# Whole network (graph layer, edge attention, top-2 expert FFN) as one hand-synchronised five-engine kernel

A Trainium2 kernel in raw Bass, reviewed for correctness before it was run.

## The reference

~~~python
import numpy as np
import jax
import jax.numpy as jnp
def _softmax(x, axis=-1):
    return jax.nn.softmax(x, axis=axis)
def _gelu(x):
    return jax.nn.gelu(x, approximate=True)
def _silu(x):
    return jax.nn.silu(x)
def _sigmoid(x):
    return jax.nn.sigmoid(x)
def _layernorm(x, axis=-1, eps=1e-05):
    m = jnp.mean(x, axis=axis, keepdims=True)
    v = jnp.var(x, axis=axis, keepdims=True)
    return (x - m) / jnp.sqrt(v + eps)
def _scatter_add(tgt, idx, src, axis=0):
    return tgt.at[idx].add(src)
def _segment_sum(src, seg, n):
    return jax.ops.segment_sum(src, seg, n)
kernel_name = 'mk_adj_ffn_d1_adj_r2_227715'
def setup_inputs(seed: int=0):
    np.random.seed(seed)
    _w = jnp.asarray
    def _rec_inputs():
        import jax
        import jax.numpy as jnp
        _gk = jax.random.key(seed)
        x = -0.0002928 + 1 * jax.random.normal(jax.random.fold_in(_gk, 1), (32, 256, 128), jnp.float32)
        _a = jax.random.bernoulli(jax.random.fold_in(_gk, 2), 0.03125, (32, 256, 256))
        _a = jnp.logical_or(_a, jnp.swapaxes(_a, -1, -2))
        _a = jnp.logical_or(_a, jnp.eye(256, dtype=bool))
        _af = _a.astype(jnp.float32)
        _af = _af * jax.random.uniform(jax.random.fold_in(_gk, 3), (32, 256, 256), jnp.float32, 0.05, 1)
        adj = _af
        return (x, adj)
    x, adj = _rec_inputs()
    def _L0_gnn_setup():
        import jax, jax.numpy as jnp
        import numpy as np
        B, N, D, H = (8, 1024, 128, 512)
        RMS_EPS = 1e-06
        def _rmsnorm(h, w, eps=RMS_EPS):
            var = jnp.mean(jnp.square(h), axis=-1, keepdims=True)
            return h * jax.lax.rsqrt(var + eps) * w
        key = jax.random.key(seed)
        ks = jax.random.split(key, 5)
        x = jax.random.normal(ks[0], (B, N, D), dtype=jnp.float32)
        adjacency = jax.random.uniform(ks[1], (B, N, N), dtype=jnp.float32)
        epsilon = jnp.zeros((), dtype=jnp.float32)
        W1 = jax.random.normal(ks[2], (D, H), dtype=jnp.float32) * (1.0 / np.sqrt(D))
        b1 = jnp.zeros((H,), dtype=jnp.float32)
        rms_weight = jnp.ones((H,), dtype=jnp.float32)
        W2 = jax.random.normal(ks[3], (H, D), dtype=jnp.float32) * (1.0 / np.sqrt(H))
        b2 = jnp.zeros((D,), dtype=jnp.float32)
        return {'x': x, 'adjacency': adjacency, 'epsilon': epsilon, 'W1': W1, 'b1': b1, 'rms_weight': rms_weight, 'W2': W2, 'b2': b2}
    _L0_gnn_all = _L0_gnn_setup()
    _L0_gnn_in = {k: v for k, v in _L0_gnn_all.items() if k in ('epsilon', 'W1', 'b1', 'rms_weight', 'W2', 'b2')}
    del _L0_gnn_all
    def _L0_ffn_setup():
        import jax, jax.numpy as jnp
        import numpy as np
        B, N, D = (16, 2048, 128)
        NUM_EXPERTS, TOP_K, HEADS = (4, 2, 4)
        N_EDGES = 524288
        LN_EPS = 1e-05
        def _layernorm(x, g, b):
            mu = x.mean(-1, keepdims=True)
            var = ((x - mu) ** 2).mean(-1, keepdims=True)
            return (x - mu) * jax.lax.rsqrt(var + LN_EPS) * g + b
        def _forward(x, edge_index, W_gat, att_src, att_dst, b_gat, ln_gamma, ln_beta, W1, b1, W2, b2):
            Bc, Nc, Dc = x.shape
            M = Bc * Nc
            x_flat = x.reshape(M, Dc)
            h = (x_flat @ W_gat).reshape(M, HEADS, NUM_EXPERTS)
            loops = jnp.arange(M, dtype=edge_index.dtype)
            src = jnp.concatenate([edge_index[0], loops])
            dst = jnp.concatenate([edge_index[1], loops])
            a_src = (h * att_src).sum(-1)
            a_dst = (h * att_dst).sum(-1)
            e = jax.nn.leaky_relu(a_src[src] + a_dst[dst], negative_slope=0.2)
            e_max = jax.ops.segment_max(e, dst, num_segments=M)
            ee = jnp.exp(e - e_max[dst])
            denom = jax.ops.segment_sum(ee, dst, num_segments=M)
            alpha = ee / (denom[dst] + 1e-16)
            msg = h[src] * alpha[:, :, None]
            agg = jax.ops.segment_sum(msg, dst, num_segments=M).reshape(M, HEADS * NUM_EXPERTS) + b_gat
            scores = _layernorm(agg, ln_gamma, ln_beta).reshape(M, HEADS, NUM_EXPERTS).mean(1)
            scores = scores.reshape(Bc, Nc, NUM_EXPERTS)
            topk_s, topk_i = jax.lax.top_k(scores, TOP_K)
            w = jax.nn.softmax(topk_s, axis=-1)
            out = jnp.zeros_like(x)
            for ei in range(NUM_EXPERTS):
                g = jnp.where(topk_i == ei, w, 0.0).sum(-1)
                hh = jax.nn.gelu(x @ W1[ei] + b1[ei], approximate=False)
                out = out + g[..., None] * (hh @ W2[ei] + b2[ei])
            return out
        key = jax.random.key(seed)
        ks = jax.random.split(key, 8)
        s = 0.05
        return {'x': jax.random.normal(ks[0], (B, N, D), jnp.float32), 'W_gat': jax.random.normal(ks[1], (D, HEADS * NUM_EXPERTS), jnp.float32) * s, 'att_src': jax.random.normal(ks[2], (HEADS, NUM_EXPERTS), jnp.float32) * s, 'att_dst': jax.random.normal(ks[3], (HEADS, NUM_EXPERTS), jnp.float32) * s, 'b_gat': jnp.zeros((HEADS * NUM_EXPERTS,), jnp.float32), 'ln_gamma': jnp.ones((HEADS * NUM_EXPERTS,), jnp.float32), 'ln_beta': jnp.zeros((HEADS * NUM_EXPERTS,), jnp.float32), 'W1': jax.random.normal(ks[4], (NUM_EXPERTS, D, 2 * D), jnp.float32) * s, 'b1': jnp.zeros((NUM_EXPERTS, 2 * D), jnp.float32), 'W2': jax.random.normal(ks[5], (NUM_EXPERTS, 2 * D, D), jnp.float32) * s, 'b2': jnp.zeros((NUM_EXPERTS, D), jnp.float32), 'edge_index': jax.random.randint(ks[6], (2, N_EDGES), 0, B * N, jnp.int32)}
    _L0_ffn_all = _L0_ffn_setup()
    _L0_ffn_in = {k: v for k, v in _L0_ffn_all.items() if k in ('W_gat', 'att_src', 'att_dst', 'b_gat', 'ln_gamma', 'ln_beta', 'W1', 'b1', 'W2', 'b2', 'edge_index')}
    del _L0_ffn_all
    return {'x': x, 'adj': adj, 'L0_gnn_epsilon': _L0_gnn_in['epsilon'], 'L0_gnn_W1': _L0_gnn_in['W1'], 'L0_gnn_b1': _L0_gnn_in['b1'], 'L0_gnn_rms_weight': _L0_gnn_in['rms_weight'], 'L0_gnn_W2': _L0_gnn_in['W2'], 'L0_gnn_b2': _L0_gnn_in['b2'], 'L0_ffn_W_gat': _L0_ffn_in['W_gat'], 'L0_ffn_att_src': _L0_ffn_in['att_src'], 'L0_ffn_att_dst': _L0_ffn_in['att_dst'], 'L0_ffn_b_gat': _L0_ffn_in['b_gat'], 'L0_ffn_ln_gamma': _L0_ffn_in['ln_gamma'], 'L0_ffn_ln_beta': _L0_ffn_in['ln_beta'], 'L0_ffn_W1': _L0_ffn_in['W1'], 'L0_ffn_b1': _L0_ffn_in['b1'], 'L0_ffn_W2': _L0_ffn_in['W2'], 'L0_ffn_b2': _L0_ffn_in['b2'], 'L0_ffn_edge_index': _L0_ffn_in['edge_index']}
def reference(x, adj, L0_gnn_epsilon, L0_gnn_W1, L0_gnn_b1, L0_gnn_rms_weight, L0_gnn_W2, L0_gnn_b2, L0_ffn_W_gat, L0_ffn_att_src, L0_ffn_att_dst, L0_ffn_b_gat, L0_ffn_ln_gamma, L0_ffn_ln_beta, L0_ffn_W1, L0_ffn_b1, L0_ffn_W2, L0_ffn_b2, L0_ffn_edge_index):
    import jax
    import jax.numpy as jnp
    def _L0_gnn_ref(x, adjacency, epsilon, W1, b1, rms_weight, W2, b2):
        import jax, jax.numpy as jnp
        import numpy as np
        B, N, D, H = (8, 1024, 128, 512)
        RMS_EPS = 1e-06
        def _rmsnorm(h, w, eps=RMS_EPS):
            var = jnp.mean(jnp.square(h), axis=-1, keepdims=True)
            return h * jax.lax.rsqrt(var + eps) * w
        neighbor_sum = jnp.einsum('bnm,bmd->bnd', adjacency, x)
        agg = epsilon * x + neighbor_sum
        h = jnp.einsum('bnd,dh->bnh', agg, W1) + b1
        h = jax.nn.silu(_rmsnorm(h, rms_weight))
        out = jnp.einsum('bnh,hd->bnd', h, W2) + b2
        return out
    def _L0_ffn_ref(x, W_gat, att_src, att_dst, b_gat, ln_gamma, ln_beta, W1, b1, W2, b2, edge_index):
        import jax, jax.numpy as jnp
        import numpy as np
        B, N, D = (16, 2048, 128)
        NUM_EXPERTS, TOP_K, HEADS = (4, 2, 4)
        N_EDGES = 524288
        LN_EPS = 1e-05
        def _layernorm(x, g, b):
            mu = x.mean(-1, keepdims=True)
            var = ((x - mu) ** 2).mean(-1, keepdims=True)
            return (x - mu) * jax.lax.rsqrt(var + LN_EPS) * g + b
        def _forward(x, edge_index, W_gat, att_src, att_dst, b_gat, ln_gamma, ln_beta, W1, b1, W2, b2):
            Bc, Nc, Dc = x.shape
            M = Bc * Nc
            x_flat = x.reshape(M, Dc)
            h = (x_flat @ W_gat).reshape(M, HEADS, NUM_EXPERTS)
            loops = jnp.arange(M, dtype=edge_index.dtype)
            src = jnp.concatenate([edge_index[0], loops])
            dst = jnp.concatenate([edge_index[1], loops])
            a_src = (h * att_src).sum(-1)
            a_dst = (h * att_dst).sum(-1)
            e = jax.nn.leaky_relu(a_src[src] + a_dst[dst], negative_slope=0.2)
            e_max = jax.ops.segment_max(e, dst, num_segments=M)
            ee = jnp.exp(e - e_max[dst])
            denom = jax.ops.segment_sum(ee, dst, num_segments=M)
            alpha = ee / (denom[dst] + 1e-16)
            msg = h[src] * alpha[:, :, None]
            agg = jax.ops.segment_sum(msg, dst, num_segments=M).reshape(M, HEADS * NUM_EXPERTS) + b_gat
            scores = _layernorm(agg, ln_gamma, ln_beta).reshape(M, HEADS, NUM_EXPERTS).mean(1)
            scores = scores.reshape(Bc, Nc, NUM_EXPERTS)
            topk_s, topk_i = jax.lax.top_k(scores, TOP_K)
            w = jax.nn.softmax(topk_s, axis=-1)
            out = jnp.zeros_like(x)
            for ei in range(NUM_EXPERTS):
                g = jnp.where(topk_i == ei, w, 0.0).sum(-1)
                hh = jax.nn.gelu(x @ W1[ei] + b1[ei], approximate=False)
                out = out + g[..., None] * (hh @ W2[ei] + b2[ei])
            return out
        return _forward(x, edge_index, W_gat, att_src, att_dst, b_gat, ln_gamma, ln_beta, W1, b1, W2, b2)
    x = x + _L0_gnn_ref(_layernorm(x, axis=-1), adj, L0_gnn_epsilon, L0_gnn_W1, L0_gnn_b1, L0_gnn_rms_weight, L0_gnn_W2, L0_gnn_b2)
    x = x + _L0_ffn_ref(_layernorm(x, axis=-1), L0_ffn_W_gat, L0_ffn_att_src, L0_ffn_att_dst, L0_ffn_b_gat, L0_ffn_ln_gamma, L0_ffn_ln_beta, L0_ffn_W1, L0_ffn_b1, L0_ffn_W2, L0_ffn_b2, L0_ffn_edge_index)
    return x
_drawn_inputs = setup_inputs
def setup_inputs(seed=0):
    import zlib
    import numpy as np
    out = dict(_drawn_inputs(seed))
    spreads = {'L0_gnn_b1': (0.0, 0.1),
     'L0_gnn_rms_weight': (1.0, 0.2),
     'L0_gnn_b2': (0.0, 0.1),
     'L0_ffn_b_gat': (0.0, 0.1),
     'L0_ffn_ln_gamma': (1.0, 0.2),
     'L0_ffn_ln_beta': (0.0, 0.1),
     'L0_ffn_b1': (0.0, 0.1),
     'L0_ffn_b2': (0.0, 0.1)}
    factors = {'L0_ffn_att_src': 4.377, 'L0_ffn_att_dst': 5.727}
    for name, (base, spread) in spreads.items():
        noise = np.random.default_rng([zlib.crc32(name.encode()), seed]).standard_normal(out[name].shape)
        drawn = base * np.exp(spread * noise) if base else spread * noise
        out[name] = jnp.asarray(drawn.astype(out[name].dtype))
    for name, factor in factors.items():
        out[name] = (out[name] * factor).astype(out[name].dtype)
    return out
~~~

## The kernel

A first version; none has passed the check yet.

The kernel runs the whole block on one core. A software pipeline over 32 graphs performs layernorm, adjacency matmul, RMS-normed SiLU MLP, residual and second layernorm, and writes a table of attention terms to DRAM. Then 4160 tiles of 128 edges update a running max, denominator and weighted sum per destination node. Each tile gathers rows, combines equal destinations with an equality matrix, and scatters one leader row per destination. Finally the gates are computed for all nodes at once, and the four experts are evaluated densely and added to the residual held in SBUF.

~~~python
from contextlib import ExitStack
import concourse.bass as bass
from concourse import mybir
P = 128
GRAPHS, NODES, D = 32, 256, 128
H = 512
M = GRAPHS * NODES
TILES = M // P
EXPERTS, HEADS, F = 4, 4, 256
HK = HEADS * EXPERTS
EDGES = 524288
ECOLS = EDGES // P
ETILES = ECOLS + TILES
ROW = 2 * HEADS + HK
ACC = HEADS + HK
LN_EPS, RMS_EPS = 1e-5, 1e-6
LOW = -1e30
HC = H // P
FC = EXPERTS * F // P
GROUP = 512
GROUPS = M // GROUP
def build(nc, x, adj, eps, W1, b1, rms_w, W2, b2, W_gat, att_src, att_dst, b_gat, ln_g, ln_b,
          We1, be1, We2, be2, edges, out):
    fp32, i32 = mybir.dt.float32, mybir.dt.int32
    ALU, ACT, AX = mybir.AluOpType, mybir.ActivationFunctionType, mybir.AxisListType
    ctx = ExitStack()
    with ctx:
        def sb(name, shape, dt=fp32):
            return ctx.enter_context(nc.sbuf_tensor("sb_" + name, shape, dt))
        def pb(name, shape, dt=fp32):
            return ctx.enter_context(nc.psum_tensor("ps_" + name, shape, dt))
        def sem(name):
            return ctx.enter_context(nc.semaphore(name))
        table = nc.dram_tensor("table", [M + 1, ROW], fp32, kind="Internal").ap()
        state = nc.dram_tensor("state", [M + 1, ROW], fp32, kind="Internal").ap()
        ident = sb("ident", [P, P])
        ones = sb("ones", [P, P])
        lower = sb("lower", [P, P])
        epsI = sb("epsI", [P, 4 * P])
        eps_c = sb("eps_c", [P, 1])
        w1 = sb("w1", [P, H])
        b1_c = sb("b1_c", [P, HC])
        rms_c = sb("rms_c", [P, HC])
        w2 = sb("w2", [P, HC, D])
        b2_r = sb("b2_r", [P, D])
        wcat = sb("wcat", [P, ROW])
        watt = sb("watt", [P, 2, HK])
        att_r = sb("att_r", [P, 2, HK])
        bgat_r = sb("bgat_r", [P, HK])
        lng_r = sb("lng_r", [P, HK])
        lnb_r = sb("lnb_r", [P, HK])
        we1 = sb("we1", [P, EXPERTS, F])
        be1_c = sb("be1_c", [P, FC])
        we2 = sb("we2", [P, FC, D])
        be2_r = sb("be2_r", [1, EXPERTS * D])
        xs = sb("xs", [P, TILES, D])
        x2nT = sb("x2nT", [P, M])
        adjs = sb("adjs", [P, 2, 2, NODES])
        st = sb("st", [P, 2, 6])
        mv = sb("mv", [P, 2, 2, 2])
        var = sb("var", [P, 6])
        root = sb("root", [P, 6])
        nhalf = sb("nhalf", [P, 6])
        newt = sb("newt", [P, 6])
        st2 = sb("st2", [P, 2, 6])
        mv2 = sb("mv2", [P, 2, 2, 2])
        xn = sb("xn", [P, 2, 2, D])
        adjT = sb("adjT", [P, 2, 2, NODES])
        aggT = sb("aggT", [P, 2, NODES])
        sq = sb("sq", [P, 2, HC, NODES])
        rb = sb("rb", [P, NODES])
        uu = sb("uu", [P, 2, HC, NODES])
        ss = sb("ss", [P, 2, HC, NODES])
        x2n = sb("x2n", [P, 2, 2, D])
        x2nTc = sb("x2nTc", [P, 2, NODES])
        tb = sb("tb", [P, 2, 2, ROW])
        srcs = sb("srcs", [P, ECOLS + TILES], i32)
        dsts = sb("dsts", [P, ECOLS + TILES], i32)
        idx = sb("idx", [P, 2], i32)
        zrow = sb("zrow", [P, ROW])
        st0 = sb("st0", [P, ROW])
        dstf = sb("dstf", [P, 1])
        srow = sb("srow", [P, ROW])
        drow = sb("drow", [P, ROW])
        strow = sb("strow", [P, ROW])
        newrow = sb("newrow", [P, ROW])
        eq = sb("eq", [P, P])
        pen = sb("pen", [P, P])
        masked = sb("masked", [P, HEADS, P])
        small = sb("small", [P, 8, HEADS])
        vals = sb("vals", [P, ACC])
        lead = sb("lead", [P, 4])
        sidx = sb("sidx", [P, 1], i32)
        agg = sb("agg", [P, TILES, ROW])
        gf = sb("gf", [P, TILES, HK])
        gw = sb("gw", [P, TILES, HK])
        gs = sb("gs", [P, 5, TILES])
        sc = sb("sc", [P, TILES, EXPERTS])
        gates = sb("gates", [P, TILES, EXPERTS])
        hh = [m[:, 0:ECOLS].bitcast(fp32).rearrange("p (c n) -> p c n", c=FC) for m in (srcs, dsts)]
        gcol = sb("gcol", [P, 2, EXPERTS])
        bank_T = pb("T", [P, 512])
        bank_A = pb("A", [P, 512])
        ps_H = pb("H", [P, 2, HC, NODES])
        bank_O = pb("O", [P, 512])
        bank_S = pb("S", [P, 512])
        ps_T = bank_T[:, :].rearrange("p (m n) -> p m n", m=2)
        ps_A, ps_Q = bank_A[:, 0:NODES], bank_A[:, NODES:NODES + 2]
        ps_O = bank_O[:, 0:2 * D].rearrange("p (u d) -> p u d", u=2)
        ps_B = bank_O[:, 2 * D:2 * D + 2 * ROW]
        ps_R, ps_X = bank_S[:, 0:NODES], bank_S[:, NODES:2 * NODES]
        halfH = [ps_H[:, k, 2 * j:2 * j + 2, :].rearrange("p a b -> p (a b)") for k in range(2) for j in range(2)]
        names = ["xn_ready", "adjT_in_psum", "adjT_ready", "aggT_in_psum", "aggT_ready",
                 "h_in_psum", "sq_ready", "ss_in_psum", "u_ready", "s_ready", "o_in_psum", "x1_ready",
                 "x2n_ready", "x2nT_in_psum", "x2nT_ready", "tb_in_psum", "tb_ready", "weights", "ld_gat",
                 "const_a", "const_b", "gat_w", "wcat_ready", "state_init", "pool_const",
                 "edges_loaded", "edges_ready", "idx_ready", "dstf_ready", "eq_ready", "as_in_psum",
                 "mnew_ready", "ee_in", "ee_ready", "vals_ready", "sum_in_psum", "newrow_ready",
                 "setup_chain", "edge_chain", "gate_chain", "comb_chain", "ln1_stats", "ln1_mv", "ln2_stats", "ln2_mv", "x_b2", "ms_ready", "newton", "root_ready", "rb_in_psum", "rb_ready", "gate_newton", "agg_in",
                 "gates_e", "gates_exp", "gates_ready", "hh_in_psum", "hh_ready", "eo_in_psum", "eo_used",
                 "iota_done", "zero_done", "sig_done"]
        s = {n: sem(n) for n in names}
        x_loaded = [sem(f"x_loaded{p}") for p in range(2)]
        adj_loaded = [sem(f"adj_loaded{p}") for p in range(2)]
        tb_stored = [sem(f"tb_stored{p}") for p in range(2)]
        src_in, dst_in, state_in, row_stored = ([sem(f"{n}{p}") for p in range(2)]
                                                for n in ("src_in", "dst_in", "state_in", "row_stored"))
        out_stored = [sem(f"out_stored{p}") for p in range(2)]
        x_t = x.rearrange("g (u q) d -> g q u d", q=P)
        adj_t = adj.rearrange("g (u q) m -> g q u m", q=P)
        out_t = out.rearrange("g (u q) d -> g q u d", q=P)
        tab_t = table[0:M, :].rearrange("(g u q) c -> g q u c", u=2, q=P)
        FIRST, LOOP_FROM, LOOP_TO, END = -2, 6, GRAPHS - 2, GRAPHS + 5
        def piped(eng, step):
            for i in range(FIRST, LOOP_FROM):
                step(i, i % 2)
            with eng.Fori(LOOP_FROM // 2, LOOP_TO // 2) as j:
                step(2 * j, 0)
                step(2 * j + 1, 1)
            for i in range(LOOP_TO, END):
                step(i, i % 2)
        def on(i, lag):
            return not isinstance(i, int) or 0 <= i - lag < GRAPHS
        def some(eng, semaphore, value, most=GRAPHS):
            if not isinstance(value, int):
                eng.wait_ge(semaphore, value)
            elif value > 0:
                eng.wait_ge(semaphore, value if most is None else min(value, most))
        def alone(eng):
            eng.wait_ge(s["pool_const"], 2)
        def half(i, p):
            return (i - p) // 2 if isinstance(i, int) else (i - p) >> 1
        block = ctx.enter_context(nc.Block())
        @block.sync
        def _(sp):
            n = 0
            for dst, src in (
                (w1[:, :], W1), (b1_c[:, :], b1.rearrange("(c p) -> p c", p=P)),
                (rms_c[:, :], rms_w.rearrange("(c p) -> p c", p=P)),
                (w2[:, :, :], W2.rearrange("(c p) d -> p c d", p=P)),
                (b2_r[:, :], b2[None, :].to_broadcast([P, D])),
                (eps_c[:, :], eps[None, :].to_broadcast([P, 1])),
                (we1[:, :, :], We1.rearrange("e d f -> d e f")),
                (be1_c[:, :], be1.rearrange("e (c p) -> p (e c)", p=P)),
                (we2[:, :, :], We2.rearrange("e (c p) d -> p (e c) d", p=P)),
                (be2_r[:, :], be2.rearrange("e d -> (e d)")[None, :]),
                (wcat[:, 2 * HEADS:ROW], W_gat),
                (att_r[:, 0, :], att_src.rearrange("h k -> (h k)")[None, :].to_broadcast([P, HK])),
                (att_r[:, 1, :], att_dst.rearrange("h k -> (h k)")[None, :].to_broadcast([P, HK])),
                (bgat_r[:, :], b_gat[None, :].to_broadcast([P, HK])),
                (lng_r[:, :], ln_g[None, :].to_broadcast([P, HK])),
                (lnb_r[:, :], ln_b[None, :].to_broadcast([P, HK])),
            ):
                with nc.allow_non_contiguous_dma(reason="small constants"):
                    sp.dma_start(dst, src).then_inc(s["weights"], 16)
                n += 1
            assert n == 16
            sp.dma_start(srcs[:, 0:ECOLS], edges[0, :].rearrange("(p c) -> p c", p=P)).then_inc(s["edges_loaded"], 16)
            sp.dma_start(dsts[:, 0:ECOLS], edges[1, :].rearrange("(p c) -> p c", p=P)).then_inc(s["edges_loaded"], 16)
            sp.wait_ge(s["zero_done"], 2)
            sp.dma_start(table[M:M + 1, :], zrow[0:1, :]).then_inc(s["state_init"], 16)
            sp.dma_start(state[M:M + 1, :], st0[0:1, :]).then_inc(s["state_init"], 16)
            for t in range(TILES):
                sp.dma_start(state[t * P:(t + 1) * P, :], st0[:, :]).then_inc(s["state_init"], 16)
            def step(i, p):
                q = 1 - p
                if on(i, -2):
                    some(sp, x_loaded[p], 16 * half(i + 2, p), None)
                    sp.dma_start(xs[:, bass.ds(2 * (i + 2), 2), :], x_t[bass.ds(i + 2, 1), :, :, :][0]).then_inc(x_loaded[p], 16)
                if on(i, -1):
                    some(sp, s["adjT_in_psum"], i)
                    sp.dma_start(adjs[:, q, :, :], adj_t[bass.ds(i + 1, 1), :, :, :][0]).then_inc(adj_loaded[q], 16)
                if on(i, 5):
                    sp.wait_ge(s["tb_ready"], i - 4)
                    sp.dma_start(tab_t[bass.ds(i - 5, 1), :, :, :][0], tb[:, q, :, :]).then_inc(tb_stored[q], 16)
            piped(sp, step)
            for p in range(2):
                sp.wait_ge(row_stored[p], 16 * ETILES // 2)
            sp.dma_start(agg[:, :, :], state[0:M, :].rearrange("(t q) c -> q t c", q=P)).then_inc(s["agg_in"], 16)
            def estore(g, p):
                sp.wait_ge(s["eo_used"], 4 * g + 4)
                sp.dma_start(out_t[bass.ds(2 * g, 2), :, :, :].rearrange("g q u d -> q g u d"),
                             xs[:, bass.ds(4 * g, 4), :].rearrange("q (g u) d -> q g u d", g=2)).then_inc(out_stored[p], 16)
            with sp.Fori(0, GROUPS // 2) as j:
                estore(2 * j, 0)
                estore(2 * j + 1, 1)
            for p in range(2):
                sp.wait_ge(out_stored[p], 16 * GROUPS // 2)
                sp.wait_ge(tb_stored[p], 16 * GRAPHS // 2)
        @block.gpsimd
        def _(pool):
            pool.memset(ident[:, :], 0.0).then_inc(s["const_a"], 1)
            pool.memset(ones[:, :], 1.0).then_inc(s["const_a"], 1)
            pool.wait_ge(s["const_a"], 2)
            pool.affine_select(out=ident[:, :], in_=ident[:, :], compare_op=ALU.not_equal, fill=1.0,
                               base=0, pattern=[[-1, P]], channel_multiplier=1).then_inc(s["pool_const"], 1)
            pool.affine_select(out=lower[:, :], in_=ones[:, :], compare_op=ALU.is_gt, fill=0.0,
                               base=0, pattern=[[-1, P]], channel_multiplier=1).then_inc(s["pool_const"], 1)
            pool.iota(srcs[:, ECOLS:ECOLS + TILES], pattern=[[P, TILES]], base=0, channel_multiplier=1).then_inc(s["iota_done"], 1)
            pool.iota(dsts[:, ECOLS:ECOLS + TILES], pattern=[[P, TILES]], base=0, channel_multiplier=1).then_inc(s["iota_done"], 1)
            pool.memset(zrow[:, :], 0.0).then_inc(s["zero_done"], 1)
            pool.memset(st0[:, 0:HEADS], LOW).then_inc(s["const_b"], 1)
            pool.memset(st0[:, HEADS:ROW], 0.0).then_inc(s["zero_done"], 1)
            pool.wait_ge(s["const_b"], 1)
            pool.wait_ge(s["state_init"], 16 * (TILES + 2))
            for p in range(2):
                pool.wait_ge(tb_stored[p], 16 * GRAPHS // 2)
            last_row = pool.to_reg(M)
            def gather(rows, source, column, signal):
                pool.indirect_dma_start(rows[:, :], None, source, bass.IndirectOffsetOnAxis(ap=idx[:, column:column + 1], axis=0),
                                        bounds_check=last_row, oob_is_err=False).then_inc(signal, 16)
            def edge_tile(t, p):
                done, indices = pool.to_reg(t + 1), pool.to_reg(2 * t + 2)
                alone(pool)
                pool.wait_ge(s["idx_ready"], indices)
                gather(srow, table, 0, src_in[p])
                gather(drow, table, 1, dst_in[p])
                gather(strow, state, 1, state_in[p])
                alone(pool)
                pool.wait_ge(s["newrow_ready"], done)
                pool.indirect_dma_start(state, bass.IndirectOffsetOnAxis(ap=sidx[:, 0:1], axis=0), newrow[:, :], None,
                                        bounds_check=last_row, oob_is_err=False).then_inc(row_stored[p], 16)
            with pool.Fori(0, ETILES // 2) as j:
                edge_tile(2 * j, 0)
                edge_tile(2 * j + 1, 1)
        @block.tensor
        def _(pe):
            pe.wait_ge(s["pool_const"], 2)
            pe.wait_ge(s["weights"], 16 * 16)
            def step(i, p):
                q = 1 - p
                if on(i, 0):
                    pe.wait_ge(adj_loaded[p], 16 * half(i, p) + 16)
                    some(pe, s["adjT_ready"], i)
                    for nt in range(2):
                        for mt in range(2):
                            last = nc.tensor.transpose(ps_T[:, mt, nt * P:(nt + 1) * P],
                                                       adjs[:, p, nt, mt * P:(mt + 1) * P], ident[:, :])
                    last.then_inc(s["adjT_in_psum"], 1)
                if on(i, 2):
                    pe.wait_ge(s["root_ready"], i + 2)
                    some(pe, s["x2nT_ready"], i - 4)
                    some(pe, s["rb_ready"], i - 2)
                    for u in range(2):
                        last = nc.tensor.matmul(ps_R[:, u * P:(u + 1) * P], root[:, 2 + u:3 + u].to_broadcast([P, P]),
                                                ident[:, :], start=True, stop=True)
                    last.then_inc(s["rb_in_psum"], 1)
                if on(i, 5):
                    pe.wait_ge(s["x2nT_ready"], i - 4)
                    pe.wait_ge(s["wcat_ready"], 2)
                    some(pe, s["tb_ready"], i - 5)
                    some(pe, s["x1_ready"], i - 3)
                    for u in range(2):
                        last = nc.tensor.matmul(ps_B[:, u * ROW:(u + 1) * ROW],
                                                x2nTc[:, q, u * P:(u + 1) * P], wcat[:, :], start=True, stop=True)
                    last.then_inc(s["tb_in_psum"], 1)
                if on(i, 4):
                    pe.wait_ge(s["x2n_ready"], i - 3)
                    some(pe, s["x2nT_ready"], i - 4)
                    for u in range(2):
                        last = nc.tensor.transpose(ps_X[:, u * P:(u + 1) * P], x2n[:, p, u, :], ident[:, :])
                    last.then_inc(s["x2nT_in_psum"], 1)
                if on(i, 1):
                    pe.wait_ge(s["aggT_ready"], i)
                    some(pe, s["u_ready"], i - 2)
                    for c in range(HC):
                        last = nc.tensor.matmul(ps_H[:, q, c, :], w1[:, c * P:(c + 1) * P], aggT[:, q, :], start=True, stop=True)
                    last.then_inc(s["h_in_psum"], 1)
                if on(i, 0):
                    pe.wait_ge(s["xn_ready"], i + 1)
                    pe.wait_ge(s["adjT_ready"], i + 1)
                    some(pe, s["aggT_ready"], i)
                    some(pe, s["ms_ready"], i + 3, None)
                    for mt in range(2):
                        last = nc.tensor.matmul(ps_A, xn[:, p, mt, :], adjT[:, p, mt, :],
                                                start=(mt == 0), stop=(mt == 1))
                    last.then_inc(s["aggT_in_psum"], 1)
                if on(i, 3):
                    pe.wait_ge(s["s_ready"], i - 2)
                    some(pe, s["x1_ready"], i - 3)
                    some(pe, s["tb_ready"], i - 4)
                    for nt in range(2):
                        for c in range(HC):
                            last = nc.tensor.matmul(ps_O[:, nt, :], ss[:, q, c, nt * P:(nt + 1) * P], w2[:, c, :],
                                                    start=(c == 0), stop=(c == HC - 1))
                    last.then_inc(s["o_in_psum"], 1)
                if on(i, 1):
                    pe.wait_ge(s["sq_ready"], i)
                    some(pe, s["ms_ready"], i + 3, None)
                    some(pe, s["aggT_ready"], i + 1)
                    for u in range(2):
                        for c in range(HC):
                            last = nc.tensor.matmul(ps_Q[:, u:u + 1], sq[:, q, c, u * P:(u + 1) * P], ones[:, 0:1],
                                                    start=(c == 0), stop=(c == HC - 1))
                    last.then_inc(s["ss_in_psum"], 1)
            piped(pe, step)
            def edge_tile(t, p, j):
                pe.wait_ge(s["dstf_ready"], t + 1)
                pe.wait_ge(src_in[p], 16 * j + 16)
                nc.tensor.matmul(bank_T[:, 0:P], dstf[:, 0:1].to_broadcast([P, P]), ident[:, :], start=True, stop=True)
                for h in range(HEADS):
                    last = nc.tensor.matmul(halfH[0][:, h * P:(h + 1) * P], srow[:, h:h + 1].to_broadcast([P, P]),
                                            ident[:, :], start=True, stop=True)
                last.then_inc(s["as_in_psum"], 1)
                pe.wait_ge(s["vals_ready"], t + 1)
                nc.tensor.matmul(bank_S[:, 0:ACC], eq[:, :], vals[:, :], start=True, stop=True).then_inc(s["sum_in_psum"], 1)
            with pe.Fori(0, ETILES // 2) as j:
                edge_tile(2 * j, 0, j)
                edge_tile(2 * j + 1, 1, j)
            bank = halfH
            obank = [bank_T[:, :], bank_A[:, :]]
            pe.wait_ge(s["gates_ready"], 1)
            def experts(g, p, outs):
                for c in range(FC):
                    if not isinstance(g, int) or g < GROUPS:
                        some(pe, s["hh_ready"], 8 * g + c - 3, None)
                        nc.tensor.matmul(bank[c % 4], we1[:, c // 2, (c % 2) * P:(c % 2) * P + P],
                                         x2nT[:, bass.ds(g * GROUP, GROUP)], start=True, stop=True).then_inc(s["hh_in_psum"], 1)
                    if outs and c % 2:
                        k = c // 2
                        pe.wait_ge(s["hh_ready"], 8 * g)
                        some(pe, s["eo_used"], 4 * (g - 1) + k - 1, None)
                        nc.tensor.matmul(obank[k % 2], ones[0:1, :], be2_r[:, :], start=True, stop=False)
                        for j in range(FC):
                            last = nc.tensor.matmul(obank[k % 2][:, (j // 2) * D:(j // 2 + 1) * D],
                                                    hh[1 - p][:, j, k * P:(k + 1) * P], we2[:, j, :],
                                                    start=False, stop=(j == FC - 1))
                        last.then_inc(s["eo_in_psum"], 1)
            experts(0, 0, False)
            experts(1, 1, True)
            with pe.Fori(1, GROUPS // 2) as j:
                experts(2 * j, 0, True)
                experts(2 * j + 1, 1, True)
            experts(GROUPS, 0, True)
        @block.scalar
        def _(act):
            act.wait_ge(s["weights"], 16 * 16)
            act.wait_ge(s["pool_const"], 2)
            def step(i, p):
                q = 1 - p
                if on(i, 2):
                    act.wait_ge(s["rb_in_psum"], i - 1)
                    some(act, s["x2nT_in_psum"], i - 3)
                    some(act, s["u_ready"], i - 2)
                    nc.scalar.activation(rb[:, :], ps_R, ACT.Identity).then_inc(s["rb_ready"], 1)
                if on(i, 4):
                    act.wait_ge(s["x2nT_in_psum"], i - 3)
                    some(act, s["tb_in_psum"], i - 5)
                    nc.scalar.activation(x2nTc[:, p, :], ps_X, ACT.Identity)
                    nc.scalar.activation(x2nT[:, bass.ds((i - 4) * NODES, NODES)], ps_X,
                                         ACT.Identity).then_inc(s["x2nT_ready"], 1)
                if on(i, 1):
                    act.wait_ge(s["h_in_psum"], i)
                    some(act, s["ss_in_psum"], i - 2)
                    for c in range(HC):
                        last = nc.scalar.activation(sq[:, q, c, :], ps_H[:, q, c, :], ACT.Square, bias=b1_c[:, c:c + 1])
                    last.then_inc(s["sq_ready"], 1)
                if on(i, 2):
                    act.wait_ge(s["u_ready"], i - 1)
                    some(act, s["o_in_psum"], i - 3)
                    for c in range(HC):
                        last = nc.scalar.activation(ss[:, p, c, :], uu[:, p, c, :], ACT.Silu, scale=rms_c[:, c:c + 1])
                    last.then_inc(s["s_ready"], 1)
            piped(act, step)
            with act.Fori(0, ETILES) as t:
                act.wait_ge(s["mnew_ready"], t + 1)
                nc.scalar.activation(small[:, 4:6, :], small[:, 2:4, :], ACT.Exp).then_inc(s["ee_ready"], 1)
            act.wait_ge(s["gates_e"], 1)
            nc.scalar.activation(gates[:, :, :], sc[:, :, :], ACT.Exp).then_inc(s["gates_exp"], 1)
            bank = halfH
            def experts(g, p):
                some(act, s["eo_in_psum"], 4 * g - 4, None)
                for c in range(FC):
                    act.wait_ge(s["hh_in_psum"], 8 * g + c + 1)
                    nc.scalar.activation(hh[p][:, c, :], bank[c % 4], ACT.Gelu, bias=be1_c[:, c:c + 1]).then_inc(s["hh_ready"], 1)
            experts(0, 0)
            experts(1, 1)
            with act.Fori(1, GROUPS // 2) as j:
                experts(2 * j, 0)
                experts(2 * j + 1, 1)
        @block.vector
        def _(dve):
            V = nc.vector
            setup = [0]
            def link1(ins):
                setup[0] += 1
                ins.then_inc(s["setup_chain"], 1)
                dve.wait_ge(s["setup_chain"], setup[0])
            dve.wait_ge(s["weights"], 16 * 16)
            dve.wait_ge(s["pool_const"], 2)
            link1(V.memset(epsI[:, :], 0.0))
            for k in (0, 3):
                link1(V.tensor_scalar(epsI[:, k * P:(k + 1) * P], ident[:, :], eps_c[:, 0:1], None, ALU.mult))
            for k in range(2):
                link1(V.tensor_tensor(watt[:, k, :], wcat[:, 2 * HEADS:ROW], att_r[:, k, :], ALU.mult))
                V.reduce_sum(wcat[:, k * HEADS:(k + 1) * HEADS],
                             watt[:, k, :].rearrange("p (h k) -> p h k", h=HEADS), AX.X).then_inc(s["wcat_ready"], 1)
            link1(V.memset(var[:, :], 1.0))
            dve.wait_ge(s["edges_loaded"], 32)
            V.tensor_scalar(srcs[:, 0:ECOLS], srcs[:, 0:ECOLS], M - 1, None, ALU.min).then_inc(s["edges_ready"], 1)
            V.tensor_scalar(dsts[:, 0:ECOLS], dsts[:, 0:ECOLS], M, None, ALU.min).then_inc(s["edges_ready"], 1)
            def link(name, value, ins):
                ins.then_inc(s[name], 1)
                dve.wait_ge(s[name], value)
            def mean_var(k, n, src, stats, mvs):
                for u in range(2):
                    last = V.bn_stats(stats[:, u, :], src[u])
                last.then_inc(s[f"{k}_stats"], 1)
                alone(dve)
                dve.wait_ge(s[f"{k}_stats"], n)
                for u in range(2):
                    last = V.bn_aggr(mvs[:, u, :], stats[:, u, :])
                last.then_inc(s[f"{k}_mv"], 1)
            def rsqrt(name, v, y, w, scratch, count, per):
                n = [0]
                def chain(ins):
                    n[0] += 1
                    ins.then_inc(s[name], 1)
                    dve.wait_ge(s[name], count * per + n[0])
                chain(V.tensor_scalar(y.bitcast(i32), v.bitcast(i32), 1, None, ALU.logical_shift_right))
                V.tensor_scalar(w, v, -0.5, None, ALU.mult)
                chain(V.tensor_scalar(y.bitcast(i32), y.bitcast(i32), -1.0, float(0x5F3759DF), ALU.mult, ALU.add))
                for it in range(4):
                    chain(V.tensor_tensor(scratch, y, y, ALU.mult))
                    chain(V.tensor_tensor(scratch, scratch, w, ALU.mult))
                    last = V.scalar_tensor_tensor(y, scratch, 1.5, y, ALU.add, ALU.mult)
                    if it < 3:
                        chain(last)
                assert n[0] == per
                return last
            def tiles(g):
                return [xs[:, bass.ds(2 * g + u, 1), :].squeeze(1) for u in range(2)]
            def step(i, p):
                q = 1 - p
                if on(i, -1):
                    dve.wait_ge(s["ln1_mv"], i + 2)
                    last = V.tensor_scalar(var[:, 0:2], mv[:, q, :, 1], LN_EPS, None, ALU.add)
                if on(i, 2):
                    dve.wait_ge(s["ss_in_psum"], i - 1)
                    last = V.tensor_scalar(var[:, 2:4], ps_Q, 1.0 / H, RMS_EPS, ALU.mult, ALU.add)
                if on(i, 4):
                    dve.wait_ge(s["ln2_mv"], i - 3)
                    last = V.tensor_scalar(var[:, 4:6], mv2[:, p, :, 1], LN_EPS, None, ALU.add)
                if on(i, -1) or on(i, 2) or on(i, 4):
                    link("ms_ready", i + 3, last)
                    some(dve, s["rb_in_psum"], i - 2)
                    rsqrt("newton", var[:, :], root[:, :], nhalf[:, :], newt[:, :], i + 1, 13).then_inc(s["root_ready"], 1)
                    dve.wait_ge(s["root_ready"], i + 2)
                else:
                    V.tensor_copy(newt[:, 0:1], var[:, 0:1]).then_inc(s["ms_ready"], 1)
                if on(i, -1):
                    some(dve, s["aggT_in_psum"], i)
                    for u in range(2):
                        last = V.tensor_scalar(xn[:, q, u, :], tiles(i + 1)[u], mv[:, q, u, 0:1], root[:, u:u + 1], ALU.subtract, ALU.mult)
                    last.then_inc(s["xn_ready"], 1)
                if on(i, 4):
                    some(dve, s["x2nT_in_psum"], i - 5)
                    for u in range(2):
                        last = V.tensor_scalar(x2n[:, p, u, :], tiles(i - 4)[u], mv2[:, p, u, 0:1], root[:, 4 + u:5 + u], ALU.subtract, ALU.mult)
                    last.then_inc(s["x2n_ready"], 1)
                if on(i, 5):
                    dve.wait_ge(s["tb_in_psum"], i - 4)
                    some(dve, tb_stored[q], 16 * half(i - 5, q), None)
                    V.tensor_copy(tb[:, q, :, :], ps_B.rearrange("p (u c) -> p u c", u=2)).then_inc(s["tb_ready"], 1)
                if on(i, -2):
                    alone(dve)
                    dve.wait_ge(x_loaded[p], 16 * half(i + 2, p) + 16)
                    mean_var("ln1", i + 3, tiles(i + 2), st, mv[:, p, :, :])
                if on(i, 0):
                    dve.wait_ge(s["adjT_in_psum"], i + 1)
                    some(dve, s["aggT_in_psum"], i - 1)
                    V.tensor_tensor(adjT[:, p, :, :].rearrange("p a b -> p (a b)"), bank_T[:, :], epsI[:, :], ALU.add).then_inc(s["adjT_ready"], 1)
                    dve.wait_ge(s["aggT_in_psum"], i + 1)
                    some(dve, s["h_in_psum"], i - 1)
                    V.tensor_copy(aggT[:, p, :], ps_A).then_inc(s["aggT_ready"], 1)
                if on(i, 3):
                    xg = xs[:, bass.ds(2 * (i - 3), 2), :]
                    link("x_b2", i - 2, V.tensor_tensor(xg, xg, b2_r[:, :].unsqueeze(1).to_broadcast([P, 2, D]), ALU.add))
                    dve.wait_ge(s["o_in_psum"], i - 2)
                    V.tensor_tensor(xg, xg, ps_O, ALU.add).then_inc(s["x1_ready"], 1)
                    alone(dve)
                    dve.wait_ge(s["x1_ready"], i - 2)
                    mean_var("ln2", i - 2, tiles(i - 3), st2, mv2[:, q, :, :])
                if on(i, 2):
                    dve.wait_ge(s["rb_ready"], i - 1)
                    some(dve, s["s_ready"], i - 3)
                    for c in range(HC):
                        last = V.scalar_tensor_tensor(uu[:, p, c, :], ps_H[:, p, c, :], b1_c[:, c:c + 1], rb[:, :], ALU.add, ALU.mult)
                    last.then_inc(s["u_ready"], 1)
            piped(dve, step)
            dve.wait_ge(s["edges_ready"], 2)
            dve.wait_ge(s["iota_done"], 2)
            LINKS = 11
            def edge_tile(t, p, j):
                k = [0]
                def chain(ins):
                    k[0] += 1
                    ins.then_inc(s["edge_chain"], 1)
                    dve.wait_ge(s["edge_chain"], LINKS * t + k[0])
                dve.wait_ge(row_stored[1 - p], 16 * j + 16 * p)
                V.tensor_copy(idx[:, 0:1], srcs[:, bass.ds(t, 1)]).then_inc(s["idx_ready"], 1)
                V.tensor_copy(idx[:, 1:2], dsts[:, bass.ds(t, 1)]).then_inc(s["idx_ready"], 1)
                V.tensor_copy(dstf[:, :], dsts[:, bass.ds(t, 1)]).then_inc(s["dstf_ready"], 1)
                dve.wait_ge(s["dstf_ready"], t + 1)
                dve.wait_ge(s["as_in_psum"], t + 1)
                V.tensor_scalar(eq[:, :], bank_T[:, 0:P], dstf[:, 0:1], None, ALU.is_equal).then_inc(s["eq_ready"], 1)
                dve.wait_ge(s["eq_ready"], t + 1)
                chain(V.tensor_scalar(pen[:, :], eq[:, :], -1.0, -LOW, ALU.add, ALU.mult))
                chain(V.tensor_tensor(masked[:, :, :], halfH[0].rearrange("p (h n) -> p h n", h=HEADS),
                                      pen[:, :].unsqueeze(1).to_broadcast([P, HEADS, P]), ALU.add))
                chain(V.reduce_max(small[:, 0, :], masked[:, :, :], AX.X))
                for signal in (src_in, dst_in, state_in):
                    dve.wait_ge(signal[p], 16 * j + 16)
                V.tensor_tensor(small[:, 1, :], srow[:, 0:HEADS], drow[:, HEADS:2 * HEADS], ALU.add)
                chain(V.tensor_tensor(small[:, 0, :], small[:, 0, :], drow[:, HEADS:2 * HEADS], ALU.add))
                chain(V.scalar_tensor_tensor(small[:, 6:8, :], small[:, 0:2, :], 0.2, small[:, 0:2, :], ALU.mult, ALU.max))
                chain(V.tensor_tensor(newrow[:, 0:HEADS], small[:, 6, :], strow[:, 0:HEADS], ALU.max))
                V.tensor_tensor(small[:, 2, :], small[:, 7, :], newrow[:, 0:HEADS], ALU.subtract)
                V.tensor_tensor(small[:, 3, :], strow[:, 0:HEADS], newrow[:, 0:HEADS], ALU.subtract).then_inc(s["mnew_ready"], 1)
                chain(V.tensor_tensor(masked[:, 0, :], eq[:, :], lower[:, :], ALU.mult))
                chain(V.reduce_sum(lead[:, 0:1], masked[:, 0, :], AX.X))
                chain(V.tensor_scalar(lead[:, 1:2], lead[:, 0:1], 1.0, float(1 << 20), ALU.min, ALU.mult))
                V.tensor_tensor(sidx[:, :], lead[:, 1:2], dstf[:, :], ALU.add)
                dve.wait_ge(s["ee_ready"], t + 1)
                V.tensor_copy(vals[:, 0:HEADS], small[:, 4, :])
                V.tensor_tensor(vals[:, HEADS:ACC].rearrange("p (h k) -> p h k", h=HEADS),
                                srow[:, 2 * HEADS:ROW].rearrange("p (h k) -> p h k", h=HEADS),
                                small[:, 4, :].unsqueeze(2).to_broadcast([P, HEADS, EXPERTS]), ALU.mult).then_inc(s["vals_ready"], 1)
                V.tensor_tensor(newrow[:, HEADS:2 * HEADS], strow[:, HEADS:2 * HEADS], small[:, 5, :], ALU.mult)
                chain(V.tensor_tensor(newrow[:, 2 * HEADS:ROW].rearrange("p (h k) -> p h k", h=HEADS),
                                      strow[:, 2 * HEADS:ROW].rearrange("p (h k) -> p h k", h=HEADS),
                                      small[:, 5, :].unsqueeze(2).to_broadcast([P, HEADS, EXPERTS]), ALU.mult))
                dve.wait_ge(s["sum_in_psum"], t + 1)
                chain(V.tensor_tensor(newrow[:, HEADS:ROW], newrow[:, HEADS:ROW], bank_S[:, 0:ACC], ALU.add))
                V.tensor_copy(lead[:, 2:3], lead[:, 0:1]).then_inc(s["newrow_ready"], 1)
                assert k[0] == LINKS, k[0]
            with dve.Fori(0, ETILES // 2) as j:
                edge_tile(2 * j, 0, j)
                edge_tile(2 * j + 1, 1, j)
            gates_n = [0]
            def glink(ins):
                gates_n[0] += 1
                ins.then_inc(s["gate_chain"], 1)
                dve.wait_ge(s["gate_chain"], gates_n[0])
            def heads(t):
                return t.rearrange("p t (h k) -> p t h k", h=HEADS)
            def over(t, shape, axis):
                return t.unsqueeze(axis).to_broadcast(shape)
            T16 = [P, TILES, HK]
            dve.wait_ge(s["agg_in"], 16)
            den = agg[:, :, HEADS:2 * HEADS]
            glink(V.tensor_scalar(den, den, 1e-16, None, ALU.add))
            glink(V.reciprocal(den, den))
            for t in range(HEADS):
                last = V.tensor_tensor(gf[:, :, t * EXPERTS:(t + 1) * EXPERTS], agg[:, :, 2 * HEADS + t * EXPERTS:2 * HEADS + (t + 1) * EXPERTS],
                                       over(agg[:, :, HEADS + t], [P, TILES, EXPERTS], 2), ALU.mult)
            glink(last)
            glink(V.tensor_tensor(gf[:, :, :], gf[:, :, :], over(bgat_r[:, :], T16, 1), ALU.add))
            mean, gvar, groot = gs[:, 0, :], gs[:, 1, :], gs[:, 2, :]
            glink(V.reduce_sum(mean, gf[:, :, :], AX.X))
            glink(V.tensor_scalar(mean, mean, 1.0 / HK, None, ALU.mult))
            glink(V.tensor_tensor(gf[:, :, :], gf[:, :, :], over(mean, T16, 2), ALU.subtract))
            glink(V.tensor_tensor(gw[:, :, :], gf[:, :, :], gf[:, :, :], ALU.mult))
            glink(V.reduce_sum(gvar, gw[:, :, :], AX.X))
            glink(V.tensor_scalar(gvar, gvar, 1.0 / HK, LN_EPS, ALU.mult, ALU.add))
            glink(rsqrt("gate_newton", gvar, groot, gs[:, 3, :], gs[:, 4, :], 0, 13))
            glink(V.tensor_tensor(gf[:, :, :], gf[:, :, :], over(groot, T16, 2), ALU.mult))
            glink(V.tensor_tensor(gf[:, :, :], gf[:, :, :], over(lng_r[:, :], T16, 1), ALU.mult))
            glink(V.tensor_tensor(gf[:, :, :], gf[:, :, :], over(lnb_r[:, :], T16, 1), ALU.add))
            glink(V.reduce_sum(sc[:, :, :], gf[:, :, :].rearrange("p t (h k) -> p t k h", h=HEADS), AX.X))
            glink(V.tensor_scalar(sc[:, :, :], sc[:, :, :], 1.0 / HEADS, None, ALU.mult))
            beaten = gw[:, :, 0:12].rearrange("p t (e f) -> p t e f", e=EXPERTS)
            for f in range(EXPERTS):
                for e in range(f + 1, EXPERTS):
                    V.tensor_tensor(beaten[:, :, e, f], sc[:, :, f], sc[:, :, e], ALU.is_ge)
                    last = V.tensor_tensor(beaten[:, :, f, e - 1], sc[:, :, e], sc[:, :, f], ALU.is_gt)
            glink(last)
            cnt = gf[:, :, 0:EXPERTS]
            glink(V.reduce_sum(cnt, beaten, AX.X))
            glink(V.tensor_scalar(cnt, cnt, 1.5, None, ALU.is_lt))
            glink(V.reduce_max(mean, sc[:, :, :], AX.X))
            V.tensor_tensor(sc[:, :, :], sc[:, :, :], over(mean, [P, TILES, EXPERTS], 2), ALU.subtract).then_inc(s["gates_e"], 1)
            dve.wait_ge(s["gates_exp"], 1)
            glink(V.tensor_tensor(gates[:, :, :], gates[:, :, :], cnt, ALU.mult))
            glink(V.reduce_sum(mean, gates[:, :, :], AX.X))
            glink(V.reciprocal(mean, mean))
            V.tensor_tensor(gates[:, :, :], gates[:, :, :], over(mean, [P, TILES, EXPERTS], 2), ALU.mult).then_inc(s["gates_ready"], 1)
            dve.wait_ge(s["gates_ready"], 1)
            ebank = [bank_T[:, :], bank_A[:, :]]
            with dve.Fori(0, GROUPS, 1) as g:
                for k in range(4):
                    t = 4 * g + k
                    row = xs[:, bass.ds(t, 1), :].squeeze(1)
                    gate = gcol[:, k % 2, :]
                    dve.wait_ge(s["eo_in_psum"], t + 1)
                    V.tensor_copy(gate, gates[:, bass.ds(t, 1), :].squeeze(1)).then_inc(s["comb_chain"], 1)
                    dve.wait_ge(s["comb_chain"], 4 * t + 1)
                    for e in range(EXPERTS):
                        ins = V.scalar_tensor_tensor(row, ebank[k % 2][:, e * D:(e + 1) * D], gate[:, e:e + 1], row, ALU.mult, ALU.add)
                        if e < EXPERTS - 1:
                            ins.then_inc(s["comb_chain"], 1)
                            dve.wait_ge(s["comb_chain"], 4 * t + 2 + e)
                    ins.then_inc(s["eo_used"], 1)
_INS = ["x", "adj", "L0_gnn_epsilon", "L0_gnn_W1", "L0_gnn_b1", "L0_gnn_rms_weight", "L0_gnn_W2", "L0_gnn_b2",
        "L0_ffn_W_gat", "L0_ffn_att_src", "L0_ffn_att_dst", "L0_ffn_b_gat", "L0_ffn_ln_gamma", "L0_ffn_ln_beta",
        "L0_ffn_W1", "L0_ffn_b1", "L0_ffn_W2", "L0_ffn_b2", "L0_ffn_edge_index"]
def kernel(**inputs):
    import numpy as np
    import concourse.bacc as bacc
    from concourse import mybir as mb
    from concourse.bass_utils import run_bass_kernel_spmd
    nc = bacc.Bacc("TRN2", target_bir_lowering=False, num_devices=1)
    arrays, args = {}, []
    for name in _INS:
        a = np.ascontiguousarray(inputs[name])
        if a.ndim == 0:
            a = a.reshape(1)
        arrays[f"in_{name}"] = a
        args.append(nc.dram_tensor(f"in_{name}", a.shape, mb.dt.from_np(a.dtype), kind="ExternalInput").ap())
    args.append(nc.dram_tensor("out_x", (GRAPHS, NODES, D), mb.dt.float32, kind="ExternalOutput").ap())
    build(nc, *args)
    r = run_bass_kernel_spmd(nc, [arrays], core_ids=[0])
    return r.results[0]["out_x"]
~~~

## The check

The check is the build for the chip, then a run in the instruction-level simulator with its race detector on. The run must end, and the outputs must be finite and agree with the reference within bounds. The ways it can end:

A. it passes
B. a data race: two accesses to the same memory (SBUF, PSUM or DRAM) that nothing orders, a PSUM bank conflict among them
C. a semaphore race: a wait that different increments can meet, or an increment or clear that is not ordered with a wait and can change what the wait sees
D. deadlock or hang: instructions wait on each other for ever, whether the build finds the cycle, the simulator stops, or the run times out
E. NaN or inf turns up in an output or on the way
F. wrong values: finite, but they differ from the reference by more than the check allows
G. a read of memory that was never written or still holds another tile's data, or an access out of bounds
H. the build refuses the kernel: no space, an operand or instruction that the hardware rules do not allow, or a check of the builder such as low-precision accumulation
I. the chip stops the program with an error

## The review, before the run

**Pipeline PSUM sharing.**
- Bank S holds `ps_R` and `ps_X`. PE writes `ps_X` without waiting for `rb_ready`. ACT's `some(act, s["x2nT_in_psum"], i - 3)` makes ACT read `ps_R` only after that write. The next `ps_R` write waits for `x2nT_ready >= i-4` and `rb_ready >= i-2`. At i=34, where no `ps_R` write remains, `x2nT_ready >= 30` covers the last `rb` read through ACT order. Closed.
- Bank A (`ps_A`, `ps_Q`): both PE groups wait for `ms_ready >= i+3` and the matching `aggT_ready`. Closed.
- Bank O (`ps_O`, `ps_B`): crossed by `x1_ready >= i-3` and `tb_ready >= i-4`. Closed.
- `ps_H` parities lie in separate bank pairs and are freed by `u_ready >= i-2`.

**Deadlock in the pipeline.** The PE order is T(i), R(i-2), B(i-5), X(i-4), H(i-1), A(i), O(i-3), Q(i-1). DVE's root in step i needs Q(i-2), which PE issues in step i-1. `tb` needs B, which comes before A, and `adjT` needs T. ACT's `sq` needs only H and older work. No cycle. The tail to i=36 is capped by `min(value, most)`.

**Counts.**
- `rsqrt` makes 2 + 4·2 + 3 = 13 links, as asserted.
- `ms_ready` gains one per step, including both else branches, and gives i+3.
- `root_ready` runs without a gap from i=-1 to 35 and gives i+2.
- The edge tile has 11 links, as asserted.
- `weights` is 256, `state_init` is 16·66, and each `tb_stored` is 256.
- `row_stored` reaches 33280 and `edge_chain` 45760. Nothing shown gives a counter limit, so these stay a small risk.

**Edge tiles.**
- State read-after-write: `dve.wait_ge(row_stored[1 - p], 16 * j + 16 * p)` names exactly tile t-1 for both parities. It precedes `idx_ready`, hence the gather.
- `srow`: PE's read is closed by `as_in_psum`, DVE's by program order before `idx_ready`.
- `newrow` and `sidx` are rewritten only after the previous scatter landed.
- `eq` and `vals` are released by `sum_in_psum`, `small` by `ee_ready` and `mnew_ready`.
- The Trainium skill's DMA page says repeated scatter indices lose writes. Here followers get `dst + 2^20` and fail the bounds check, so indices within one scatter are unique. The values are exact in fp32.

**Indices.** Sources clamp to M-1, and destinations at or above M go to spare row M. This matches clamped gathers and dropped segment sums. Row M of both DRAM tensors is initialised.

**Experts.**
- Bank reuse: `hh_ready >= 8g+c-3`.
- Output banks: `eo_used >= t-1`.
- The `hh` halves alias `srcs` and `dsts`, and are written only after `gates_ready`. ACT's rewrite waits for `eo_in_psum >= 4g-4`.
- The bias matmul starts the full 512 columns and later slices accumulate. This agrees with the skill's PSUM page on bits cleared per bank. `stop` falls only on the last slice, a small doubt.

**Same-engine hazards.** Each DVE read-after-write has its own wait or a wait on a later DVE instruction. `nhalf`, for example, is covered by the second link.

**Space and reads.** SBUF is about 178 KiB per partition and PSUM is exactly eight banks. `var` is preset to 1.0, so unused root columns are finite. All `newrow` columns are written.

**Numerics.** The integer seed rounds in fp32, but four Newton steps recover it. Masks of -1e30 stay finite, and exp of them gives zero. Ties follow the lower index. A near tie flipping a gate is possible but rare.

**Least trust:** the edge loop. It has 4160 serial tiles with four indirect DMAs each, register-valued waits and large counts. A build restriction or simulator run time would most likely bite there. No ordering hole was found.

Chances: A 56%, B 6%, C 4%, D 9%, E 2%, F 8%, G 3%, H 10%, I 2%.

Forecast: A.

## The result

The version passed the check.

## Why

The pass shows that the build accepted the kernel, that the run ended, and that the race detector and the value check were satisfied for the inputs drawn. No earlier try and no run with a line left out is shown. What follows comes from the code, and none of the altered versions mentioned below was run.

**Bank S, shared by `ps_R` and `ps_X`.** In step i PE writes `ps_R` for graph i-2 and later `ps_X` for graph i-4, without waiting for `rb_ready` between them. ACT holds its read back with `some(act, s["x2nT_in_psum"], i - 3)`, and that count is reached only when step i's transposes are done. Going back, PE waits for `x2nT_ready` and `rb_ready` before the next `ps_R`. Without the ACT wait, ACT could read the bank while PE writes it.

**Bank A, shared by `ps_A` and `ps_Q`.** DVE reads `ps_Q` and then signals `link("ms_ready", i + 3, last)`. Both PE groups wait for that value. The count holds because the `else` branch at i=-2 also increments `ms_ready`; its increment at i=36 meets no later wait. Dropping that branch would leave the count one short from the first step.

**Rolled loop.** Inside `Fori`, `on` is always true, so every stage must be valid for i from 6 to 29. Lag 5 needs i of at least 5, and lag -2 needs i of at most 29. `LOOP_FROM` and `LOOP_TO` are even, so halving them for the `Fori` neither repeats nor skips a step, and the literal parities agree with i. A `LOOP_TO` of `GRAPHS` would address graphs 32 and 33.

**State between edge tiles.** `dve.wait_ge(row_stored[1 - p], 16 * j + 16 * p)` asks for j scatters of the other parity when p is 0 and j+1 when p is 1. That is tile t-1 in both cases. It stands before `idx_ready`, which releases the gathers. Waiting only for tile t-2, the previous one of the same parity, would let tile t gather rows that tile t-1 had not yet stored.

**Equal destinations in one tile.** Destinations are drawn below 32768 and M is 8192, so about 96 of 128 lanes go to spare row M in a typical edge tile. The matrix `eq` sums each group, and every lane of a group computes the same `newrow`. The leader rule then lets one lane store it. Since the rows are equal, the sum through `eq` carries the value, and the leader rule keeps the in-bounds indices of one scatter unique.

**Out-of-range edges.** Sources clamp to M-1. Destinations clamp to M, whose row is excluded by `state[0:M, :]`. About three sources in four are clamped, so a disagreement with the reference would have touched most edges.

**Initial state.** SP waits for `zero_done` only. The `LOW` columns are covered because their memset precedes the last `zero_done` memset in Pool's program. The 66 stores match `16 * (TILES + 2)`.

**Expert banks.** `hh_ready >= 8g+c-3` names the previous user of `bank[c % 4]`, four chunks earlier. The output wait names the one two tiles earlier.

**Not settled.** Epsilon is zero in the inputs, so `epsI` adds only zeros and its block placement is untested. How close any gate came to a tie is not shown.

## On a chip

The Trainium skill's TensorE, ScalarE and DMA pages describe silicon behaviour such as table-based activations and transfers that finish out of order, and the pass does not measure how the chip's values for `Gelu`, `Silu` and `Exp` compare with the bounds. The code drives `row_stored` to 33280 and `edge_chain` to 45760, and nothing shown states the width of a semaphore on the chip. Run time is also open: the code makes 4160 edge tiles strictly serial, and nothing shown measures them.

## The review in hindsight

The forecast was right. Among the arguments that carry it are the one on bank S, where the missing PE wait was not taken for a race because "ACT's `some(act, s["x2nT_in_psum"], i - 3)` makes ACT read `ps_R` only after that write", and the count showing that `row_stored` names tile t-1 for both parities.

Some places were left looser than the text allowed. "`stop` falls only on the last slice, a small doubt" could have been narrowed from the PSUM page already cited: on hardware the last-matmul flag has no observable effect, and the first-matmul flag of the bias product covers the whole bank. How the builder and the simulator treat the flag was not shown before the run. The bounds of the rolled loop and the order behind the `LOW` columns were not mentioned, though both carry the result. The remark on unique indices is true of the in-bounds ones, but the review did not say that lanes of one group hold equal rows. The zero epsilon, which leaves one path unexercised, was not noted either.

## What to carry to other kernels

Where two PSUM regions share a bank, look for the order on both sides: a writer with no wait can be safe because the reader is held until the write is done. In a pipeline with a rolled middle, put the first and last trip into every stage's range and check that literal parities agree. For gather, update and scatter on DRAM, show that the next gather is issued only after the previous scatter's full increment, since sharing a queue does not order a DMA that reads rows after an earlier DMA that writes them. Check which inputs are constants such as zero before taking a pass as proof of the path that uses them.
